# Re-timing of the start-up phase: PE warm-up length, position of the first batch's column sums, and the DVE order of early product takes and context rounding

A Trainium2 kernel in raw Bass, reviewed for correctness before it was run.

## The reference

~~~python
import numpy as np
import jax
import jax.numpy as jnp
def _softmax(x, axis=-1):
    return jax.nn.softmax(x, axis=axis)
def _gelu(x):
    return jax.nn.gelu(x, approximate=True)
def _silu(x):
    return jax.nn.silu(x)
def _sigmoid(x):
    return jax.nn.sigmoid(x)
def _layernorm(x, axis=-1, eps=1e-05):
    m = jnp.mean(x, axis=axis, keepdims=True)
    v = jnp.var(x, axis=axis, keepdims=True)
    return (x - m) / jnp.sqrt(v + eps)
def _scatter_add(tgt, idx, src, axis=0):
    return tgt.at[idx].add(src)
def _segment_sum(src, seg, n):
    return jax.ops.segment_sum(src, seg, n)
kernel_name = 'mk_flamingo_gated_d1_seqx_r2_f97a8c'
def setup_inputs(seed: int=0):
    np.random.seed(seed)
    _w = jnp.asarray
    def _rec_inputs():
        import jax
        import jax.numpy as jnp
        _rk = jax.random.key(seed)
        x = -0.000125 + 0.9999 * jax.random.normal(jax.random.fold_in(_rk, 1), (2, 1024, 2048), jnp.float32)
        _lenS = 1024 - jax.random.randint(jax.random.fold_in(_rk, 7), (2,), 0, max(1, 1024 // 4) + 1, jnp.int32)
        _lenS2 = 2048 - jax.random.randint(jax.random.fold_in(_rk, 8), (2,), 0, max(1, 2048 // 4) + 1, jnp.int32)
        _ctx_4096P = jax.random.normal(jax.random.fold_in(_rk, 11), (2, 16, 2048), jnp.float32)
        _ctx_4096c = jax.random.dirichlet(jax.random.fold_in(_rk, 511), 0.3 * jnp.ones((16,), jnp.float32), (2, 2048))
        _ctx_4096t = jnp.einsum('bsk,bkd->bsd', _ctx_4096c, _ctx_4096P)
        _ctx_4096t = _ctx_4096t * jax.lax.rsqrt(jnp.mean(jnp.square(_ctx_4096t)) + 1e-12) * 0.953939
        ctx_4096 = -5.72187e-05 + 0.999849 * (_ctx_4096t + 0.3 * jax.random.normal(jax.random.fold_in(_rk, 611), (2, 2048, 2048), jnp.float32))
        _g = jax.random.normal(jax.random.fold_in(_rk, 9001), (2, 1), jnp.float32)
        _g = jnp.sign(_g) * jnp.maximum(jnp.abs(_g), 1.0) + (_g == 0) * 1.0
        g_xattn = _g[0]
        g_ffn = _g[1]
        return (x, ctx_4096, g_xattn, g_ffn)
    x, ctx_4096, g_xattn, g_ffn = _rec_inputs()
    def _L0_xattn_setup():
        import jax, jax.numpy as jnp
        import numpy as np
        QMIN = 0.0
        QMAX = 255.0
        def fake_quant(x, scale, zp):
            s = scale.reshape(())
            z = zp.reshape(())
            q = jnp.clip(jnp.round(x / s + z), QMIN, QMAX)
            return (q - z) * s
        key = jax.random.key(seed)
        k1, k2 = jax.random.split(key)
        B, M, K, N = (4, 1024, 2048, 2048)
        x1 = jax.random.normal(k1, (B, M, K), dtype=jnp.float32)
        x2 = jax.random.normal(k2, (B, K, N), dtype=jnp.float32)
        x1_scale = jnp.full((1,), 8.0 / 255.0, dtype=jnp.float32)
        x1_zp = jnp.full((1,), 128.0, dtype=jnp.float32)
        x2_scale = jnp.full((1,), 8.0 / 255.0, dtype=jnp.float32)
        x2_zp = jnp.full((1,), 128.0, dtype=jnp.float32)
        return {'x1': x1, 'x2': x2, 'x1_scale': x1_scale, 'x1_zp': x1_zp, 'x2_scale': x2_scale, 'x2_zp': x2_zp}
    _L0_xattn_all = _L0_xattn_setup()
    _L0_xattn_in = {k: v for k, v in _L0_xattn_all.items() if k in ('x1_scale', 'x1_zp', 'x2_scale', 'x2_zp')}
    del _L0_xattn_all
    def _L0_ffn_setup():
        import jax, jax.numpy as jnp
        import numpy as np
        import math
        P = 0.8
        key = jax.random.key(seed)
        k1, k2 = jax.random.split(key)
        B, S, IN_DIM, FEATURES = (4, 1024, 2048, 2048)
        x = jax.random.normal(k1, (B, S, IN_DIM), dtype=jnp.float32)
        kernel = jax.random.bernoulli(k2, 0.1, (IN_DIM, FEATURES))
        scale = jnp.asarray(1.0 / math.sqrt(IN_DIM), dtype=jnp.float32)
        return {'x': x, 'kernel': kernel, 'scale': scale}
    _L0_ffn_all = _L0_ffn_setup()
    _L0_ffn_in = {k: v for k, v in _L0_ffn_all.items() if k in ('kernel', 'scale')}
    del _L0_ffn_all
    return {'x': x, 'ctx_4096': ctx_4096, 'g_xattn': g_xattn, 'g_ffn': g_ffn, 'L0_xattn_x1_scale': _L0_xattn_in['x1_scale'], 'L0_xattn_x1_zp': _L0_xattn_in['x1_zp'], 'L0_xattn_x2_scale': _L0_xattn_in['x2_scale'], 'L0_xattn_x2_zp': _L0_xattn_in['x2_zp'], 'L0_ffn_kernel': _L0_ffn_in['kernel'], 'L0_ffn_scale': _L0_ffn_in['scale']}
def reference(x, ctx_4096, g_xattn, g_ffn, L0_xattn_x1_scale, L0_xattn_x1_zp, L0_xattn_x2_scale, L0_xattn_x2_zp, L0_ffn_kernel, L0_ffn_scale):
    import jax
    import jax.numpy as jnp
    def _L0_xattn_ref(x1, x2, x1_scale, x1_zp, x2_scale, x2_zp):
        import jax, jax.numpy as jnp
        import numpy as np
        QMIN = 0.0
        QMAX = 255.0
        def fake_quant(x, scale, zp):
            s = scale.reshape(())
            z = zp.reshape(())
            q = jnp.clip(jnp.round(x / s + z), QMIN, QMAX)
            return (q - z) * s
        q1 = fake_quant(x1, x1_scale, x1_zp)
        q2 = fake_quant(x2, x2_scale, x2_zp)
        return jnp.matmul(q1, q2)
    def _L0_ffn_ref(x, kernel, scale):
        import jax, jax.numpy as jnp
        import numpy as np
        import math
        P = 0.8
        in_dim = x.shape[-1]
        num_excitatory = round(in_dim * P)
        x_exc = x[..., :num_excitatory]
        x_inh = x[..., num_excitatory:]
        x_ei = jnp.concatenate([x_exc, -P / (1.0 - P) * x_inh], axis=-1)
        out = jnp.einsum('bsi,if->bsf', x_ei, kernel.astype(x_ei.dtype))
        return scale * out
    x = x + jnp.tanh(g_xattn[0]) * _L0_xattn_ref(_layernorm(x, axis=-1), ctx_4096, L0_xattn_x1_scale, L0_xattn_x1_zp, L0_xattn_x2_scale, L0_xattn_x2_zp)
    x = x + jnp.tanh(g_ffn[0]) * _L0_ffn_ref(_layernorm(x, axis=-1), L0_ffn_kernel, L0_ffn_scale)
    return x
_drawn_inputs = setup_inputs
def setup_inputs(seed=0):
    import zlib
    import numpy as np
    out = dict(_drawn_inputs(seed))
    spreads = {}
    factors = {}
    for name, (base, spread) in spreads.items():
        noise = np.random.default_rng([zlib.crc32(name.encode()), seed]).standard_normal(out[name].shape)
        drawn = base * np.exp(spread * noise) if base else spread * noise
        out[name] = jnp.asarray(drawn.astype(out[name].dtype))
    for name, factor in factors.items():
        out[name] = (out[name] * factor).astype(out[name].dtype)
    return out
~~~

## The kernel before

This version passed the check below.

Parts that the change does not touch are left out, as marked.

~~~python
from contextlib import ExitStack
import concourse.bass as bass
from concourse import mybir
def gated_quant_ffn_kernel(nc, x, ctx_in, g_attn, g_ffn, x1_scale, x1_zp, x2_scale, x2_zp, kw, kw_scale, out):
    F32, BF16, F16, F8, U8 = (mybir.dt.float32, mybir.dt.bfloat16, mybir.dt.float16,
                              mybir.dt.float8e4, mybir.dt.uint8)
    ALU, ACT = mybir.AluOpType, mybir.ActivationFunctionType
    AX = mybir.AxisListType
    B, S, D = x.shape
    K = ctx_in.shape[1]
    P = 128
    MT = S // P
    KT = K // P
    W = 512
    NC = D // W
    UK = W // P
    GK = 2
    NG = KT // GK
    EXC = round(D * 0.8)
    INH = -4.0
    EPS = 1e-5
    HS = 1024.0
    MAGIC = 1.5 * 2.0 ** 23
    QMAX = 255.0
# ... lines 25 to 29 left out
    with st:
        def sb(name, shape, dt):
            return st.enter_context(nc.sbuf_tensor(name, shape, dt))
        def pb(name, shape, dt):
            return st.enter_context(nc.psum_tensor(name, shape, dt))
        def sem(name):
            return st.enter_context(nc.semaphore(name))
        X = sb("X", [P, MT, D], F32)
        A1T = sb("A1T", [P, KT, MT, P], BF16)
        A2 = sb("A2", [P, 2, KT, W], BF16)
        KW = sb("KW", [P, KT, D], F8)
        XT = sb("XT", [P, 2, NC, 2, UK, P], F16)
        stage = sb("stage", [P, 4, GK, W], F32)
        uf = sb("uf", [P, 2, W], F32)
        a1 = sb("a1", [P, 2, W], BF16)
        xn = sb("xn", [P, W], F32)
        hl = sb("hl", [P, 2, 2, W], F16)
        uw = XT[:, :, :, :, :, :].rearrange("p a c h t q -> p (a c h t q)").bitcast(F32)\
            .rearrange("p (a n) -> p a n", n=D)
        aw = [uf[:, :, :].rearrange("p a n -> p (a n)").bitcast(BF16),
              hl[:, :, :, :].rearrange("p a h n -> p (a h n)").bitcast(BF16)]
        acc = sb("acc", [P, GK, W], F16)
        sums = [acc[:, :, :],
                xn[:, :].bitcast(F16).rearrange("p (a n) -> p a n", a=GK)]
        ones = sb("ones", [P, P], F16)
        bn = sb("bn", [P, 2, NC, 6], F32)
        mv1 = sb("mv1", [P, 2, 2], F32)
        mv2 = sb("mv2", [P, 2, 2], F32)
        w1 = sb("w1", [P, 2, 4], F32)
        w2 = sb("w2", [P, 2, 4], F32)
        rs1 = sb("rs1", [P, 2, NC], F32)
        rsum = sb("rsum", [P, 1], F32)
        beta = sb("beta", [P, MT], F32)
        par = sb("par", [P, 32], F32)
        ksc = sb("ksc", [P, 1], F32)
        gate_t = sb("gate_t", [P, 1], F32)
        pcon = sb("pcon", [P, 4], F32)
        CONSTS = 6
        Y = [pb(f"Y{i}", [P, W], F32) for i in range(4)]
        corr = pb("corr", [P, NC, W], F32)
        kw_u8 = KW[:, :, :].bitcast(U8)
        KH = KT // 2
        far = KW[:, :, :].rearrange("p t n -> p (t n)").bitcast(F32)\
            .rearrange("p (s a n) -> p s a n", a=GK, n=W)
        NEAR, FAR = 4, 8
        ROUND = NEAR + FAR
        def in_far(g):
            return isinstance(g, int) and g < 2 * ROUND and g % ROUND >= NEAR
        def staged(g):
            return far[:, g % ROUND - NEAR] if in_far(g) else stage[:, g % NEAR]
        (S1, S2, Z1, Z2, GA, GF, KS, R1, R2, C1, C2, D1, D2, N1, N2, TA, TF, AL, AD1, AD2, AK,
         AF) = range(22)
        def pc(i):
            return par[:, i:i + 1]
        scale_in = sem("scale_in")
        gain_in = sem("gain_in")
        x_first = [sem(f"x_first{m}") for m in range(MT)]
        x_next = [sem(f"x_next{i}") for i in range(2)]
        ctx_arrived = [sem(f"ctx_arrived{i}") for i in range(4)]
        far_arrived = [sem(f"far_arrived{i}") for i in range(FAR)]
        kw_in = [sem(f"kw_in{i}") for i in range(2)]
        out_stored = [sem(f"out_stored{i}") for i in range(2)]
        const_ready = sem("const_ready")
        const_step = sem("const_step")
        tanh_ready = sem("tanh_ready")
        par_step = sem("par_step")
        recip_ready = sem("recip_ready")
        center_ready = sem("center_ready")
        par_ready = sem("par_ready")
        kw_ready = sem("kw_ready")
        c_scaled = sem("c_scaled")
        c_rounded = sem("c_rounded")
        a2_first = sem("a2_first")
        a2_ready = sem("a2_ready")
        first_sums = sem("first_sums")
        acc_ready = sem("acc_ready")
        acc_zeroed = sem("acc_zeroed")
        corr_raw = sem("corr_raw")
        corr_ready = sem("corr_ready")
        bn1_parts = sem("bn1_parts")
        var1_ready = sem("var1_ready")
        w1_ready = sem("w1_ready")
        u_scaled = sem("u_scaled")
        u_rounded = sem("u_rounded")
        a1_ready = sem("a1_ready")
        a1_turned = [sem(f"a1_turned{i}") for i in range(2)]
        rsum_ready = sem("rsum_ready")
        beta_ready = sem("beta_ready")
        bn2_parts = sem("bn2_parts")
        var2_ready = sem("var2_ready")
        w2_ready = sem("w2_ready")
        hi_ready = sem("hi_ready")
        xn_ready = sem("xn_ready")
        lo_ready = sem("lo_ready")
        xt_turned = [sem(f"xt_turned{i}") for i in range(2)]
        y_ready = sem("y_ready")
        pre_ready = sem("pre_ready")
        y_taken = sem("y_taken")
        pool_step = sem("pool_step")
        block = st.enter_context(nc.Block())
        half = MT // 2
        first_groups = [(0, 0), (0, 1), (1, 0), (0, 2), (1, 1), (1, 2), (0, 3), (1, 3), (0, 4), (0, 5), (0, 6),
                        (0, 7), (1, 4), (1, 5), (1, 6), (1, 7)]
        def g1(b, c, m):
            if b == 0 and c < 2:
                return first_groups.index((c, m))
            return b * 2 * MT * NC + c * MT + m
        def g2(b, m, q):
            return (2 * b + 1) * MT * NC + NC * m + q
        def a2_users_done(C):
            b, c = divmod(C, NC)
            return g1(b, c, MT - 1) + 1
        def units(L, q=0):
            return L if isinstance(L, int) and L < MT else L * NC + (q - MT * (NC - 1))
        WARM = {(0, 1): 75, (1, 0): 40}
        def a2(n):
            return (a2_first, n) if isinstance(n, int) and n <= 3 * NG else (a2_ready, n - 3 * NG)
        def a1_turns(L, q=0):
            if isinstance(L, int) and L < MT:
                return 16 * (L // 2)
            return L * (8 * NC) + (16 * (q // 2) - 8 * NC * MT + 8 * MT)
        def xt_turns(b, T, q):
            return T * (8 * NC) + (8 * NC * MT * b + 16 * (q // 2))
        PRE_SPANS = [{2: (0, 3), 3: (3, 4)}, {1: (0, 2), 2: (2, 3), 3: (3, 4)}]
        PRES = [MT * len(spans) for spans in PRE_SPANS]
        LO, HI = 2, MT - 2
        def kw_factor(t):
            return 1.0 if (t + 1) * P <= EXC else INH if t * P >= EXC else ksc[:, :]
        def slots(eng, slot):
            for m in range(LO):
                slot(m, m)
            with eng.Fori(0, (HI - LO) // 2) as i:
                m = i * 2 + LO
                slot(m, LO)
                slot(m + 1, LO + 1)
            for m in range(HI, MT):
                slot(m, m)
        @block.sync
        def _(sp):
            def load_x(m):
                sp.dma_start(X[:, m, :], x_t[0, m]).then_inc(x_first[m], 16)
            def load_ctx(g, j=None):
                C, jj = divmod(g, NG)
                b, c = divmod(C, NC)
                if g >= ROUND:
                    sp.wait_ge(*a2(g - NEAR + 1 if g >= 2 * ROUND + NEAR else g - ROUND + 1))
                arrived = far_arrived[g % ROUND - NEAR] if in_far(g) else ctx_arrived[g % NEAR]
                sp.dma_start(staged(g), ctx_t[b, :, jj * GK:(jj + 1) * GK, c * W:(c + 1) * W])\
                    .then_inc(arrived, 16)
            def load_kw(h):
                sp.wait_ge(*a2(2 * ROUND))
                sp.dma_start(kw_u8[:, h * KH:(h + 1) * KH, :], kw_t[:, h * KH:(h + 1) * KH, :])\
                    .then_inc(kw_in[h], 16)
            def turn_tile(L):
                sp.wait_ge(a1_ready, units(L) + 1)
                sp.dma_start_transpose(A1T[:, :, L, :], aw[L % 2]).then_inc(a1_turned[L % 2], 16)
            def turn_a1(L, m, q):
                sp.wait_ge(a1_ready, units(L, q) + 1)
                sp.dma_start_transpose(A1T[:, q * UK:(q + 1) * UK, m, :], a1[:, q % 2])\
                    .then_inc(a1_turned[q % 2], 16)
            def turn_hl(b, T, q, p):
                if q == 0 and (not isinstance(T, int) or b or T >= 2):
                    sp.wait_ge(y_ready, T * NC + (g2(b, 0, 0) - NC) if not isinstance(T, int) or T >= 2
                               else g2(b - 1, MT - 2 + T, NC - 1) + 1)
                sp.wait_ge(lo_ready, T * NC + (b * MT * NC + q + 1))
                sp.dma_start_transpose(XT[:, p, q].rearrange("p h t c -> p (h t) c"),
                                       hl[:, q % 2].rearrange("p h n -> p (h n)"))\
                    .then_inc(xt_turned[q % 2], 16)
            load_x(0)
            sp.wait_ge(scale_in, 16 * 4)
            load_x(1)
            for i, t in ((GA, g_attn), (GF, g_ffn), (KS, kw_scale)):
                sp.dma_start(pc(i), t.rearrange("(a b) -> a b", a=1).broadcast_to([P, 1])).then_inc(gain_in, 16)
            for g in range(4, 8):
                load_ctx(g)
            turn_tile(0)
            load_ctx(8)
            load_ctx(9)
            load_x(2)
            load_ctx(10)
            load_ctx(11)
            turn_tile(1)
            load_ctx(12)
            load_ctx(13)
            load_x(3)
            load_ctx(14)
            load_ctx(15)
            turn_tile(2)
            load_x(4)
            load_x(5)
            turn_tile(3)
            load_x(6)
            load_x(7)
            turn_tile(4)
            load_ctx(16)
            load_ctx(17)
            for L in (5, 6, 7):
                turn_tile(L)
                load_ctx(2 * L + 8)
                load_ctx(2 * L + 9)
            for g in range(24, 28):
                load_ctx(g)
            load_kw(0)
            for g in range(28, 32):
                load_ctx(g)
            load_kw(1)
            for g in range(32, 36):
                load_ctx(g)
            for q in range(NC):
                turn_hl(0, 0, q, 0)
            def store_out(b, m, par_):
                sp.wait_ge(y_taken, g2(b, m, NC - 1) + 1)
                sp.dma_start(out_t[b, m], X[:, m, :]).then_inc(out_stored[par_], 16)
            def stored(b, m, p):
                return 16 * (b * half) + 8 * (m - p + 2)
# ... lines 245 to 253 left out
            def slot0(m, s):
                for q in range(NC):
                    turn_steps(0, m, s, q)
                    if s < LO:
                        load_ctx(4 * NG + NC * (s + 1) + q)
                    elif s < HI and q < 2:
                        load_ctx(5 * NG + NC + 2 * (s - LO) + q)
                    if s >= 1 and q == 0:
                        store_out(0, m - 1, (s - 1) % 2)
                    if s >= 1 and q == 1:
                        load_next(m - 1, (s - 1) % 2)
                    if s >= 2:
# ... lines 266 to 280 left out
            def slot1(m, s):
                for q in range(NC):
                    turn_steps(1, m, s, q)
                    if s >= 1 and q == 0:
                        p = (s - 1) % 2
                        sp.wait_ge(out_stored[p], stored(1, m - 3, p))
# ... lines 287 to 296 left out
        def _(pool):
# ... lines 298 to 357 left out
            run(0, rstd1(0, 0), 0)
            ahead, done = (0, 2, 4, 3, 2, 0, 1, 1), 0
            for L in range(1, MT):
                summed(*todo[done:done + ahead[L]])
                done += ahead[L]
                run(4 * L, rstd1(L, L % 2), 0)
            summed(*todo[done:])
            for T in range(2):
                run(4 * (MT + T), rstd2(T, T), 0)
# ... lines 367 to 384 left out
        def _(act):
# ... lines 386 to 391 left out
            def ctx_scale(g, s):
# ... lines 393 to 395 left out
                else:
                    act.wait_ge(ctx_arrived[s], 16 * (g // ROUND + 1) if isinstance(g, int) and g < 2 * ROUND
                                else (g - s) * 4 + (16 - 4 * 2 * FAR))
                    src = stage[:, s]
# ... lines 400 to 495 left out
            convert_kw(*range(0, KT - 4))
            for q in range(NC):
                hi(0, 0, q, 0)
                convert_kw(KT - 4 + q)
            hi(0, 1, 0, 1)
            def split_steps(b, m, s, q):
                if q < NC - 1:
                    if s < MT - 1:
                        hi(b, m + 1, q + 1, (s + 1) % 2)
                elif s < MT - 2:
                    hi(b, m + 2, 0, s % 2)
            def slot0(m, s):
                for q in range(NC):
                    split_steps(0, m, s, q)
                    if s >= 2:
                        u_scale(m + (MT - 2), q, s % 2, m - 2)
                    if s < LO:
                        scale(4 * NG + NC * s + q)
                        center(4 * NG + NC * s + q)
                        if s == LO - 1 and q == NC - 1:
                            a2_free(NC + 1)
                    elif s < HI and q in (1, 2):
                        j = (m - LO) * 2 + (q - 1)
                        sg = (5 * NG + 2 * (s - LO) + q - 1) % 4
                        ctx_scale(j + 5 * NG, sg)
                        ctx_center(j + 5 * NG, sg, 1, j)
                    if s >= 2:
                        u_center(m + (MT - 2), q, s % 2)
            slots(nc.scalar, slot0)
            scale(*range(6 * NG, 6 * NG + 4))
            ln1_tile(2 * MT - 2)
            ln1_tile(2 * MT - 1)
            quantized(6)
            scale(*range(7 * NG, 7 * NG + 4))
            quantized(7)
            for q in range(NC):
                hi(1, 0, q, 0)
            hi(1, 1, 0, 1)
            def slot1(m, s):
                for q in range(NC):
                    split_steps(1, m, s, q)
            slots(nc.scalar, slot1)
        @block.tensor
        def _(pe):
            pe.wait_ge(const_ready, CONSTS)
            def product1(b, c, m):
                C, y, L = b * NC + c, g1(b, c, m), b * MT + m
                if m:
                    pe.wait_ge(*a2(NG * (C + 1)))
                if b == 0:
                    pe.wait_ge(a1_turned[m % 2], a1_turns(m) + 16)
                else:
                    for q in (NC - 2, NC - 1):
                        pe.wait_ge(a1_turned[q % 2], a1_turns(L, q) + 16)
                if y >= 4:
                    pe.wait_ge(y_taken, y - 3)
                for t in range(KT):
                    if m == 0 and t % GK == 0:
                        pe.wait_ge(*a2(NG * C + t // GK + 1))
                    last = nc.tensor.matmul(Y[y % 4][:, :], A1T[:, t, m, :], A2[:, C % 2, t, :],
                                            start=(t == 0), stop=(t == KT - 1))
                last.then_inc(y_ready, 1)
            def column_sums(C):
                if C >= NC:
                    pe.wait_ge(pre_ready, PRES[0])
                    pe.wait_ge(acc_ready, NG * (C + 1 - NC))
                else:
                    pe.wait_ge(first_sums, (NG - 1) * (C + 1))
                for t in range(GK):
                    src = acc[:, t, :] if C >= NC else sums[C % 2][:, t]
                    last = nc.tensor.matmul(corr[:, C % NC, :], ones[:, :], src,
                                            start=(t == 0), stop=(t == GK - 1))
                last.then_inc(corr_raw, 1)
            def product2(b, m, q, p):
                for t in range(KT):
                    if isinstance(m, int) and m == 0 and q == 0 and t % UK == 0:
                        u = t // UK
                        pe.wait_ge(xt_turned[u % 2], xt_turns(b, m, u) + 16)
                    for h in range(2):
                        last = nc.tensor.matmul(Y[q % 4][:, :], XT[:, p, t // UK, h, t % UK, :],
                                                KW[:, t, q * W:(q + 1) * W],
                                                start=(t == 0 and h == 0), stop=(t == KT - 1 and h == 1))
                last.then_inc(y_ready, 1)
            def keep_warm(n):
                for _ in range(n):
                    nc.tensor.matmul(corr[:, NC - 1, 0:P], ones[:, :], ones[:, :], start=True, stop=True)
            pe.wait_ge(*a2(4))
            keep_warm(110)
            for c, m in first_groups:
                if (c, m) in WARM:
                    keep_warm(WARM[c, m])
                product1(0, c, m)
                if (c, m) in ((1, half - 1), (1, half)):
                    column_sums(0 if m < half else 1)
            for b in range(B):
                for c in range(2 if b == 0 else 0, NC):
                    for m in range(MT):
                        product1(b, c, m)
                        if m == 0 and b * NC + c > NC:
                            column_sums(b * NC + c)
                        if m == 0 and b == 0:
                            column_sums(c)
                def slot(m, s):
                    for q in range(NC):
                        pe.wait_ge(y_taken, m * NC + (g2(b, 0, q) - 3))
                        if q == 0 and s == 0:
                            if b == 0:
                                pe.wait_ge(kw_ready, KT)
                        elif q == 0:
                            for i in (NC - 2, NC - 1):
                                pe.wait_ge(xt_turned[i % 2], xt_turns(b, m, i) + 16)
                        if not isinstance(m, int):
                            nc.tensor.matmul(corr[:, NC - 1, 0:1], ones[:, :], ones[:, 0:1], start=True, stop=True)
                        product2(b, m, q, s % 2)
                    if b == 0 and s == LO - 1:
                        column_sums(NC)
                slots(nc.tensor, slot)
        @block.vector
        def _(dve):
            n = [0]
            def step(ins):
                n[0] += 1
                ins.then_inc(par_step, 1)
                dve.wait_ge(par_step, n[0])
            ts, tt = nc.vector.tensor_scalar, nc.vector.tensor_tensor
            dve.wait_ge(scale_in, 16 * 4)
            nc.vector.reciprocal(par[:, R1:R2 + 1], par[:, S1:S2 + 1]).then_inc(recip_ready, 1)
            def centers():
                z, c, d, ng = (par[:, i:i + 2] for i in (Z1, C1, D1, N1))
                step(ts(c, z, 0.0, QMAX, ALU.max, ALU.min))
                step(ts(c, c, MAGIC, None, ALU.add))
                step(ts(ng, c, -1.0, None, ALU.mult))
                step(ts(c, c, -MAGIC, None, ALU.add))
                tt(d, c, z, ALU.subtract).then_inc(center_ready, 1)
            def gains():
                dve.wait_ge(center_ready, 1)
                dve.wait_ge(gain_in, 16 * 3)
                dve.wait_ge(tanh_ready, 1)
                step(ts(pc(AL), pc(TA), pc(S1), pc(S2), ALU.mult, ALU.mult))
                step(ts(par[:, AD1:AD2 + 1], par[:, D1:D2 + 1], pc(AL), None, ALU.mult))
                ts(pc(AK), pc(AD1), pc(D2), float(K), ALU.mult, ALU.mult).then_inc(par_ready, 1)
                ts(pc(AF), pc(TF), pc(KS), 1.0 / HS, ALU.mult, ALU.mult).then_inc(par_ready, 1)
                dve.wait_ge(par_ready, 2)
            def gate(t):
                nc.vector.memset(t, 0.0)
            def stats(src, k, mv, parts, count, var_ready):
                if not isinstance(count, int) or count > 1:
                    dve.wait_ge(var_ready, count - 1)
                gate(mv)
                for q in range(NC):
                    last = nc.vector.bn_stats(bn[:, k, q], src[:, q * W:(q + 1) * W])
                last.then_inc(parts, 1)
                dve.wait_ge(parts, count)
                gate(gate_t[:, :])
                nc.vector.bn_aggr(mv, bn[:, k]).then_inc(var_ready, 1)
            def stats1(L, m, p, first=None):
                if first is not None:
                    dve.wait_ge(x_first[first], 16)
                else:
                    dve.wait_ge(x_next[p], (m - p) * 8 + 16)
                if not isinstance(L, int) or L >= 2:
                    dve.wait_ge(w1_ready, L - 1)
                stats(X[:, m], 0, mv1[:, p], bn1_parts, L + 1, var1_ready)
            def stats2(b, T, p):
                if isinstance(T, int):
                    dve.wait_ge(y_taken, g1(b, NC - 1, T) + 1)
                if not isinstance(T, int) or b or T >= 2:
                    dve.wait_ge(w2_ready, T + (b * MT - 1))
                    dve.wait_ge(lo_ready, T * NC + (b * MT - 1) * NC)
                stats(X[:, T], 1, mv2[:, p], bn2_parts, T + (b * MT + 1), var2_ready)
            def u_round(L, q):
                dve.wait_ge(u_scaled, units(L, q) + 1)
                ts(uf[:, q % 2], uf[:, q % 2], QMAX, MAGIC, ALU.min, ALU.add).then_inc(u_rounded, 1)
            def row_beta(L, m, p):
                if isinstance(L, int) and L < MT:
                    dve.wait_ge(a1_ready, L + 1)
                    src = rs1[:, p, 0:1]
                else:
                    dve.wait_ge(a1_ready, units(L, NC - 1) + 1)
                    dve.wait_ge(beta_ready, L)
                    nc.vector.reduce_sum(rsum[:, :], rs1[:, p], axis=AX.X).then_inc(rsum_ready, 1)
                    dve.wait_ge(rsum_ready, L - (MT - 1))
                    src = rsum[:, :]
                ts(beta[:, bass.ds(m, 1)], src, pc(AD2), pc(AK), ALU.mult, ALU.add).then_inc(beta_ready, 1)
            def tile_round(L):
                dve.wait_ge(u_scaled, L + 1)
                ts(uw[:, L % 2], uw[:, L % 2], QMAX, MAGIC, ALU.min, ALU.add).then_inc(u_rounded, 1)
            def ctx_round(g, s):
                dve.wait_ge(c_scaled, g + 1)
                src = staged(g) if isinstance(g, int) else stage[:, s]
                ts(src, src, QMAX, MAGIC, ALU.min, ALU.add).then_inc(c_rounded, 1)
            def rounded(*gs):
                for g in gs:
                    ctx_round(g, g % 4)
            def centered(*gs):
                for g in gs:
                    C, j = divmod(g, NG)
                    if j == 0 and C == 2:
                        dve.wait_ge(y_ready, a2_users_done(0))
                        dve.wait_ge(first_sums, NG - 1)
                    dve.wait_ge(c_rounded, g + 1)
# ... lines 697 to 704 left out
                if not isinstance(g, int) or g > NC * NG:
                    dve.wait_ge(acc_ready, g - NC * NG)
                tt(acc[:, :, :], acc[:, :, :], A2[:, slot, bass.ds(j * GK, GK), :], ALU.add)\
                    .then_inc(acc_ready, 1)
            def summed(*gs):
                for g in gs:
                    ctx_sum(g, g // NG % 2, g % NG)
            def ctx_granule(g):
                C, j = divmod(g, NG)
                if j == 0:
                    acc_zero(C)
                ctx_round(g, g % 4)
                if j:
                    summed(g - 1)
                if j == NG - 1:
                    summed(g)
            def scale_corr(C):
                dve.wait_ge(corr_raw, C + 1)
                cc = corr[:, C % NC, :]
                ts(cc, cc, pc(AD1), None, ALU.mult).then_inc(corr_ready, 1)
            def pre(b, c, m):
                first, end = PRE_SPANS[b][c]
                dve.wait_ge(corr_ready, b * NC + end)
                dve.wait_ge(beta_ready, b * MT + m + 1)
                if first < c:
                    dve.wait_ge(y_taken, g1(b, c - 1, m) + 1)
                xs = X[:, m, first * W:end * W]
                cs = corr[:, first:end, :].rearrange("p c n -> p (c n)")
                nc.vector.scalar_tensor_tensor(xs, xs, beta[:, m:m + 1], cs, ALU.add, ALU.add)\
                    .then_inc(pre_ready, 1)
            def take1(b, c, m):
                y = g1(b, c, m)
                if c in PRE_SPANS[b]:
                    dve.wait_ge(pre_ready, b * PRES[0] + MT * sorted(PRE_SPANS[b]).index(c) + m + 1)
                dve.wait_ge(y_ready, y + 1)
                xs = X[:, m, c * W:(c + 1) * W]
                nc.vector.scalar_tensor_tensor(xs, Y[y % 4][:, :], pc(AL), xs, ALU.mult, ALU.add)\
                    .then_inc(y_taken, 1)
            def take2(b, m, q):
                dve.wait_ge(y_ready, m * NC + (g2(b, 0, q) + 1))
                xs = X[:, m, q * W:(q + 1) * W]
                nc.vector.scalar_tensor_tensor(xs, Y[q % 4][:, :], pc(AF), xs, ALU.mult, ALU.add)\
                    .then_inc(y_taken, 1)
            def lo(b, T, q, p):
                tu = T * NC + (b * MT * NC + q)
                if q == 0:
                    dve.wait_ge(w2_ready, T + (b * MT + 1))
                if not isinstance(T, int) or b or T or q:
                    dve.wait_ge(lo_ready, tu)
                ts(xn[:, :], X[:, T, q * W:(q + 1) * W], mv2[:, p, 0:1], w2[:, p, 2:3],
                   ALU.subtract, ALU.mult).then_inc(xn_ready, 1)
                dve.wait_ge(xn_ready, tu + 1)
                dve.wait_ge(hi_ready, tu + 1)
                tt(hl[:, q % 2, 1], xn[:, :], hl[:, q % 2, 0], ALU.subtract).then_inc(lo_ready, 1)
            def groups(b, c, ms, beside=lambda m: None):
                ms = list(ms)
                if c in PRE_SPANS[b]:
                    pre(b, c, ms[0])
                for m, after in zip(ms, ms[1:] + [None]):
                    beside(m)
                    if after is not None and c in PRE_SPANS[b]:
                        pre(b, c, after)
                    take1(b, c, m)
            def beside_chunk(C, sums, ahead):
                g = C * NG
                rounds = {2: [g + 4], 3: [g + 5, g + 6], 4: [g + 7]}
                if ahead:
                    rounds.update({6: [g + 8, g + 9], 7: [g + 10, g + 11]})
                adds = {1: [g, g + 1], 2: [g + 2], 3: [g + 3], 4: [g + 4], 5: [g + 5], 6: [g + 6], 7: [g + 7]}
                def beside(m):
                    if sums and m == 0:
                        acc_zero(C)
                    rounded(*rounds.get(m, ()))
                    if sums:
                        summed(*adds.get(m, ()))
                return beside
            def stats_of(L):
                stats1(L, L, L % 2, first=L)
            stats_of(0)
            centers()
            def both(*gs):
                for g in gs:
                    rounded(g)
                    centered(g)
            both(0, 1, 2, 3)
            tile_round(0)
            stats_of(1)
            both(4, 5, 6, 7)
            tile_round(1)
            both(8, 9)
            gains()
            for L in range(2):
                row_beta(L, L, L)
            stats_of(2)
            both(10, 11)
            tile_round(2)
            both(12, 13)
            stats_of(3)
            row_beta(2, 2, 0)
            both(14, 15)
            taken = {3: 2, 4: 2, 5: 2, 6: 1, 7: 1}
            done = 0
            for L in range(3, MT):
                tile_round(L)
                if L == 3:
                    stats_of(4)
                if L + 2 < MT:
                    stats_of(L + 2)
                if L > 3:
                    row_beta(L - 1, L - 1, (L - 1) % 2)
                for c, m in first_groups[done:done + taken[L]]:
                    take1(0, c, m)
                done += taken[L]
            row_beta(7, 7, 1)
            for i, (c, m) in enumerate(first_groups[done:first_groups.index((1, half))]):
                take1(0, c, m)
                rounded(16 + 2 * i, 17 + 2 * i)
            plan = {half: ([24, 25], [16, 17, 18, 19]), half + 1: ([26, 27], [20, 21, 22, 23])}
            def third_chunk(m):
                if m in plan:
                    centered(*plan[m][1])
                    rounded(*plan[m][0])
            groups(0, 1, range(half, MT), third_chunk)
            for c in range(3):
                scale_corr(c)
            groups(0, 2, range(MT), beside_chunk(3, sums=False, ahead=False))
            def last_chunk(b):
                scale_corr(b * NC + NC - 1)
                def split(m):
                    if 0 < m <= 2:
                        stats2(b, m - 1, m - 1)
                    if m >= MT - NC:
                        lo(b, 0, m - (MT - NC), 0)
                groups(b, NC - 1, range(MT), split)
                lo(b, 1, 0, 1)
            last_chunk(0)
            def split_steps(b, m, s, q):
                if s < MT - 2 and q == 2:
                    stats2(b, m + 2, s % 2)
                if q < NC - 1:
                    if s < MT - 1:
                        lo(b, m + 1, q + 1, (s + 1) % 2)
                elif s < MT - 2:
                    lo(b, m + 2, 0, s % 2)
                if q:
                    take2(b, m, q - 1)
                elif s:
                    take2(b, m - 1, NC - 1)
            def slot0(m, s):
                for q in range(NC):
                    split_steps(0, m, s, q)
                    if s < LO:
                        ctx_granule(4 * NG + NC * s + q)
                    elif s < HI and q in (1, 2):
                        j = (m - LO) * 2 + (q - 1)
                        sg = (5 * NG + 2 * (s - LO) + q - 1) % 4
                        ctx_round(j + 5 * NG, sg)
                        ctx_sum(j + 5 * NG, 1, j)
                    if s >= 2:
                        u_round(m + (MT - 2), q)
                    if q == NC - 1 and s >= 1:
                        stats1(m + (MT - 1), m - 1, (s - 1) % 2)
                if s == LO - 1:
                    acc_zero(NC + 1)
                if s >= 2:
                    row_beta(m + (MT - 2), m - 2, s % 2)
            slots(nc.vector, slot0)
            take2(0, MT - 1, NC - 1)
            for q in range(NC):
                u_round(2 * MT - 2, q)
            row_beta(2 * MT - 2, MT - 2, 0)
            groups(1, 0, range(2))
            stats1(2 * MT - 1, MT - 1, 1)
            groups(1, 0, [2])
            for q in range(NC):
                u_round(2 * MT - 1, q)
            row_beta(2 * MT - 1, MT - 1, 1)
            groups(1, 0, range(3, MT), lambda m: rounded(6 * NG + m - NC) if m >= NC else None)
            scale_corr(NC)
            scale_corr(NC + 1)
            groups(1, 1, range(MT), beside_chunk(6, sums=True, ahead=True))
            scale_corr(NC + 2)
            groups(1, 2, range(MT), beside_chunk(7, sums=True, ahead=False))
            last_chunk(1)
            def slot1(m, s):
                for q in range(NC):
                    split_steps(1, m, s, q)
            slots(nc.vector, slot1)
            take2(1, MT - 1, NC - 1)
_INS = ["x", "ctx_4096", "g_xattn", "g_ffn", "L0_xattn_x1_scale", "L0_xattn_x1_zp", "L0_xattn_x2_scale",
        "L0_xattn_x2_zp", "L0_ffn_kernel", "L0_ffn_scale"]
def kernel(**inputs):
    import numpy as np
    import concourse.bacc as bacc
    from concourse.bass_utils import run_bass_kernel_spmd
    nc = bacc.Bacc("TRN2", target_bir_lowering=False, num_devices=1)
    arrays, args = {}, []
    for name in _INS:
        a = np.ascontiguousarray(inputs[name])
        if a.ndim == 0:
            a = a.reshape(1)
        arrays[f"in_{name}"] = a
        args.append(nc.dram_tensor(f"in_{name}", a.shape, mybir.dt.from_np(a.dtype), kind="ExternalInput").ap())
    shape = arrays["in_x"].shape
    out = nc.dram_tensor("out", shape, mybir.dt.float32, kind="ExternalOutput").ap()
# ... lines 910 to 913 left out
~~~

## The change

The change keeps the PE clock warm through a longer start-up gap. It moves the column sums of chunks 2 and 3 a few products later, so that the PE does not sit waiting for Pool's sums. The DVE now drains the first two product banks before rounding tile 3, which frees Y banks sooner. The later takes shift forward to match.

~~~diff
--- before.py
+++ after.py
@@ -140,9 +140,9 @@
             b, c = divmod(C, NC)
             return g1(b, c, MT - 1) + 1
         def units(L, q=0):
             return L if isinstance(L, int) and L < MT else L * NC + (q - MT * (NC - 1))
-        WARM = {(0, 1): 75, (1, 0): 40}
+        WARM = {(0, 1): 110, (1, 0): 40}
         def a2(n):
             return (a2_first, n) if isinstance(n, int) and n <= 3 * NG else (a2_ready, n - 3 * NG)
         def a1_turns(L, q=0):
             if isinstance(L, int) and L < MT:
@@ -592,9 +592,9 @@
                     for m in range(MT):
                         product1(b, c, m)
                         if m == 0 and b * NC + c > NC:
                             column_sums(b * NC + c)
-                        if m == 0 and b == 0:
+                        if m == 4 - c and b == 0:
                             column_sums(c)
                 def slot(m, s):
                     for q in range(NC):
                         pe.wait_ge(y_taken, m * NC + (g2(b, 0, q) - 3))
@@ -801,10 +801,12 @@
             both(12, 13)
             stats_of(3)
             row_beta(2, 2, 0)
             both(14, 15)
-            taken = {3: 2, 4: 2, 5: 2, 6: 1, 7: 1}
-            done = 0
+            take1(0, 0, 0)
+            take1(0, 0, 1)
+            taken = {3: 1, 4: 2, 5: 2, 6: 1, 7: 1}
+            done = 2
             for L in range(3, MT):
                 tile_round(L)
                 if L == 3:
                     stats_of(4)
~~~

## The check

The check is the build for the chip, then a run in the instruction-level simulator with its race detector on. The run must end, and the outputs must be finite and agree with the reference within bounds. The ways it can end:

A. it passes
B. a data race: two accesses to the same memory (SBUF, PSUM or DRAM) that nothing orders, a PSUM bank conflict among them
C. a semaphore race: a wait that different increments can meet, or an increment or clear that is not ordered with a wait and can change what the wait sees
D. deadlock or hang: instructions wait on each other for ever, whether the build finds the cycle, the simulator stops, or the run times out
E. NaN or inf turns up in an output or on the way
F. wrong values: finite, but they differ from the reference by more than the check allows
G. a read of memory that was never written or still holds another tile's data, or an access out of bounds
H. the build refuses the kernel: no space, an operand or instruction that the hardware rules do not allow, or a check of the builder such as low-precision accumulation
I. the chip stops the program with an error

## The review, before the run

**Warm-up, 75 to 110.** `keep_warm` writes only `corr[:, NC - 1, 0:P]`, and it still runs before every `column_sums`. `column_sums(3)` later restarts that bank with `start=True`. Safe.

**Column sums at `m == 4 - c`.**
- For c=2 they follow `product1(0,2,2)`, y=18, which needs `y_taken >= 15`. The DVE has made 16 takes before `scale_corr(2)` waits for `corr_raw >= 3`, so there is no cycle.
- For c=3 they follow y=25, which needs 22. 24 takes are done before `scale_corr(3)`.
- `corr_raw` order stays 0, 1, 2, 3. `lo` overwrites `xn` (`sums[1]`) only after `scale_corr(3)`. Safe.

**Early takes.**
- `take1(0,0,0)` and `take1(0,0,1)` need `y_ready` 1 and 2.
- Granules 0–7 are already centred, and `row_beta(2)` has already waited for `a1_ready >= 3`, so tiles 0 and 1 can be turned.
- Nothing SP issues before `turn_tile(1)` waits on later DVE work.
- The pulled-forward takes in the loop (the last being (0,4), y=8) use tiles already rounded. Their order still follows `first_groups`. Safe.

**The count in `done`, least trusted.** The old loop took 2+2+2+1+1 = 8 groups. The new code starts with `done = 2` and adds 1+2+2+1+1 = 7, so `done` ends at 9.

The next loop walks `first_groups[done:first_groups.index((1, half))]`. The index of (1,4) is 12, so the slice shrinks from four entries to three. Its body also carries `rounded(16 + 2 * i, 17 + 2 * i)`. With i = 0..2 it rounds granules 16–21. No other line rounds 22 or 23; `plan` goes on with 24 and 25.

**Why `centered(22)` does not stop.** After `rounded(20, 21)`, `c_rounded` is 22. At m=4 `third_chunk` centres 16–19 and rounds 24 and 25, so the count becomes 24. At m=5 `centered(20, 21, 22, 23)` waits for 21 to 24, and all four are met. The increments for 24 and 25 stand in for those of 22 and 23. The DVE has seen `c_scaled >= 26`, so the reads of `far[:, 6]` and `far[:, 7]` are ordered after the scaling. The data is ordered but was never rounded.

**Values.**
- These granules never received the `QMAX, MAGIC, ALU.min, ALU.add` step, so they are ordinary quantised-range numbers.
- N2 is -(MAGIC + 128). The omitted body of `centered` presumably adds it, giving about -12,582,912 instead of an integer near zero. That is finite in bf16 `A2`.
- The chunk-2 sums go into `acc`, which is F16 with a limit of 65504, so they become -inf.
- `column_sums(2)` then puts -inf in all of `corr[:, 2, :]`.
- `scale_corr(2)` multiplies by AD1. With a zero point of exactly 128, D1 = 0 and AD1 = 0, so -inf times 0 is NaN.
- `pre(0, 2, m)` adds that to X.

**The count afterwards.** Only 62 of 64 rounds are ever signalled. The ACT centring of chunk 3 is not shown, but must wait `c_rounded >= g + 1` as the DVE does. After `rounded(27)` the count is 26, so granules 26 and 27 cannot be centred. The DVE stops at `rounded(28)` and never reaches `ctx_granule(32)`. The run would hang there.

**Which shows first.** The overflow and NaN come while chunk 2 is being summed and taken. The hang needs chunk 3. If the simulator checks finiteness as it goes, the non-finite value is reported first; if only outputs are checked, the hang is.

**Other checks.** Later waits on `c_rounded` are satisfied later than intended, never earlier, so reuse of `stage` slots stays ordered. `load_kw` still follows `a2(24)`. No shapes, dtypes or allocations change.

Chances: A 2%, B 2%, C 1%, D 43%, E 47%, F 3%, G 1%, H 0.5%, I 0.5%.

Forecast: E

## The result

The version produced NaN or inf.

~~~text
NonfiniteError: acc has 131072 nonfinite elements, 100%
~~~

## The repair

A later version passed the same check. Against the failing version:

~~~diff
--- before.py
+++ after.py
@@ -587,19 +587,19 @@
                 product1(0, c, m)
                 if (c, m) in ((1, half - 1), (1, half)):
                     column_sums(0 if m < half else 1)
             for b in range(B):
                 for c in range(2 if b == 0 else 0, NC):
                     for m in range(MT):
                         product1(b, c, m)
                         if m == 0 and b * NC + c > NC:
                             column_sums(b * NC + c)
-                        if m == 4 - c and b == 0:
+                        if b == 0 and m == 3 - c:
                             column_sums(c)
                 def slot(m, s):
                     for q in range(NC):
                         pe.wait_ge(y_taken, m * NC + (g2(b, 0, q) - 3))
                         if q == 0 and s == 0:
                             if b == 0:
                                 pe.wait_ge(kw_ready, KT)
                         elif q == 0:
                             for i in (NC - 2, NC - 1):
@@ -798,19 +798,19 @@
             stats_of(2)
             both(10, 11)
             tile_round(2)
             both(12, 13)
             stats_of(3)
             row_beta(2, 2, 0)
             both(14, 15)
             take1(0, 0, 0)
             take1(0, 0, 1)
-            taken = {3: 1, 4: 2, 5: 2, 6: 1, 7: 1}
+            taken = {3: 1, 4: 2, 5: 2, 6: 1, 7: 0}
             done = 2
             for L in range(3, MT):
                 tile_round(L)
                 if L == 3:
                     stats_of(4)
                 if L + 2 < MT:
                     stats_of(L + 2)
                 if L > 3:
                     row_beta(L - 1, L - 1, (L - 1) % 2)
~~~

## Which parts matter

Each of these was run through the same check:

- only the part of the repair at lines 596 to 596 (from `if m == 4 - c and b == 0:`) of the failing version: produced NaN or inf, as before
- only the part of the repair at lines 807 to 807 (from `taken = {3: 1, 4: 2, 5: 2, 6: 1, 7: 1}`) of the failing version: passed the check

## Why

**The fault.** The change moves two takes ahead of the loop and sets `done = 2`, with `taken = {3: 1, 4: 2, 5: 2, 6: 1, 7: 1}`. The old table added 2+2+2+1+1 = 8 to `done`. The new one ends at 2+1+2+2+1+1 = 9.

`done` also sets the trip count of the loop that follows, over `first_groups[done:first_groups.index((1, half))]`. `half` is 4 and `(1, 4)` sits at index 12. The slice therefore falls from four entries (8 to 11) to three (9 to 11).

Each trip carries `rounded(16 + 2 * i, 17 + 2 * i)`. With `i` = 0, 1, 2 only granules 16 to 21 are rounded. No takes are lost, because the ninth moved into the earlier loop. The rounding of granules 22 and 23 is lost, and no other printed line supplies it: `plan` continues with 24.

**Why nothing stopped.** In DVE order:
- `both` has rounded granules 0 to 15, and the short loop then brings `c_rounded` to 22.
- At m = 4 `third_chunk` centres 16 to 19 and rounds 24 and 25, so the count is 24.
- At m = 5 it runs `centered(20, 21, 22, 23)`. The last two wait for 23 and 24 by `dve.wait_ge(c_rounded, g + 1)`.

The increments of granules 24 and 25 satisfy those waits. The semaphore counts rounds and cannot tell which granules were rounded.

**From there to the message.** Rounding adds MAGIC = 12,582,912. The `centers` lines make N2 equal to -(MAGIC + 128) = -12,583,040 for a zero point of 128. The body of the centring is left out above; if it adds N2, as the constants imply, a rounded granule gives a small integer. An unrounded one, somewhere around 0 to 255, gives about -12,583,000.

A bf16 step at that size is 65,536, so `A2` holds -12,582,912. That is finite in bf16 but far beyond F16's 65,504.

Chunk 2 is summed into `sums[0]`, which is `acc`, declared `[P, GK, W]` in F16. It has 128 × 2 × 512 = 131,072 elements. A granule has the same shape, so one bad granule spoils every element. The message reports exactly 131072, 100%.

**The repair.** Setting `7: 0` makes `done` end at 8. The slice has four entries again and `rounded` reaches 22 and 23. That part alone passed. It is a cure: it restores the missing work and loosens no check.

The other part moves `column_sums(c)` from `m == 4 - c` to `m == 3 - c`. Alone, it still gave NaN or inf. It changes the place of the column sums in the PE's order and leaves the missing rounding as it was. The warm-up change to 110 is kept by the repair.

**Not settled.** The message does not say whether the elements were inf or NaN, or which add was caught. The lines that centre granules and form the first sums are left out. The count stays two short afterwards, so a later hang is plausible if non-finite values were allowed through, but that is not run.

## On a chip

The fault is in the program, not in the checker: the two granules would go unrounded on a chip as well, and the same arithmetic would overflow the F16 sums. A hang in the next chunk from the short `c_rounded` count is possible there, but not run. This rests on the code printed above, with the left-out centring lines inferred.

## The review in hindsight

The review found the fault and chose the right letter. The deciding step was following `done` past the loop it was edited for: "the slice shrinks from four entries to three", together with noticing that the body of that slice carries the `rounded` calls.

It then asked why `centered(22)` does not stop, and counted `c_rounded` to 24 through granules 24 and 25. That separated an immediate hang from bad data flowing on. Its value chain, about -12,582,912 in bf16 and then overflow in the F16 `acc`, names the very buffer in the tool's message. The 100% figure fits too, since every granule covers the whole of `acc`.

It weighed the hang at 43% because it was unsure whether finiteness is checked during the run. The message names an internal buffer, which settles that. Its clearing of the moved column sums agrees with the run in which only the `taken` line was mended: the sums stayed at `m == 4 - c` and the check passed.

## What to carry to other kernels

When a change alters a running counter, follow it into every later slice or loop bound that uses it, and list what else those loop bodies do. Here all takes still happened, but the rounding that rode on the trips was cut. A semaphore that counts completions does not say which item completed, so later items can satisfy the waits of skipped ones; list the item numbers produced against the item numbers consumed.
